# A change to a kernel

A Trainium2 kernel in raw Bass. Each change is traced through the code before it is run; then its result is given, and at the end why.

## The kernel

This version passes the check below. Parts that the changes do not touch are left out, as marked.

~~~python
import concourse.bass as bass
from concourse import mybir
from contextlib import ExitStack
import math
import numpy as np
P = 128
NS, NV, MU = 64, 96, 32
ROW = NS + NV
ROWA = ROW + 1
NW = 2 * NS + 2 * MU
EDGE_S = 8
OUTW = ROWA + MU
G = 4
SPARE = 8
RING = 48
X_RING = 48
GATHER_SEMS = 16
AHEAD = 60
TAIL = 10
HANDED = 2.0 ** -8
SLOTS = 4
CHUNK = 4
ROUNDS = 2
ZEROING = 3
BATCH = 7
LOADED = 3
STAGED = 4
Y_RING = 18
EPS = 1e-5
NEIGHBORS = 16.0
CONSTANTS = {
    "ident": (P, P), "weight": (P, 2 * P), "fc_w1": (2 * EDGE_S, 2 * NS), "fc_w2": (P, NW), "lin1_a": (P, ROW),
    "lin1_b": (NS, 2 * NS), "lin2_a": (P, NS + 1 + MU), "lin2_b": (P, OUTW), "sc_a": (P, ROW), "sc_b": (P, 2 * NS),
}
def batches_of(groups, first, last):
    sizes = first + [BATCH] * ((groups - sum(first) - sum(last)) // BATCH) + last
    starts = [sum(sizes[:b]) for b in range(len(sizes))]
    return list(zip(starts, sizes))
def wait(eng, sem, count):
    if count > 0:
        eng.wait_ge(sem, count)
def gnn_program(nc, xa, x_odd, x_last, src, dst, dst_rows, ea4, ea8t, constants, acc, out):
    fp32, i32 = mybir.dt.float32, mybir.dt.int32
    ALU, ACT = mybir.AluOpType, mybir.ActivationFunctionType
    NT = dst.shape[1]
    NPAIR = NT // 2
    NG = NT // G
    NODES = NT * P
    BATCHES = batches_of(NG, [2, BATCH - 2], [])
    NB = len(BATCHES)
    LOAD_OF = [(b, i) for b, (_, count) in enumerate(BATCHES) for i in range(count)]
    STATS = batches_of(NG, [], [4, BATCH - 4])
    NK = len(STATS)
    STAT_OF = [(k, i) for k, (_, count) in enumerate(STATS) for i in range(count)]
    TAIL_FIRST, TAIL_MIDDLE, TAIL_LAST = (STATS[NK - k][0] for k in (3, 2, 1))
    def after(k):
        g, count = STATS[k]
        return g + count
    def batch_rows(t, b):
        g, count = BATCHES[b]
        return t[g * G * P:(g + count) * G * P, :].rearrange("(p j) c -> p j c", p=P)
    def x_slot(pair):
        return (pair - NPAIR) % X_RING
    def group_rows(t, s):
        b, i = LOAD_OF[s]
        return batch_rows(t, b)[:, i * G:(i + 1) * G, :]
    ZEROS = acc.shape[0] // (SPARE * P)
    acc_z = acc.rearrange("(c p k) r -> c p (k r)", p=P, k=SPARE)
    with ExitStack() as ctx:
        def sb(name, shape, dt=fp32):
            return ctx.enter_context(nc.sbuf_tensor(name, shape, dt))
        def ps(name):
            return ctx.enter_context(nc.psum_tensor(name, [P, 512], fp32))
        def sem(name):
            return ctx.enter_context(nc.semaphore(name))
        constants_sb = sb("constants_sb", [P, constants.shape[1]])
        views, column = [], 0
        for rows, columns in CONSTANTS.values():
            views.append(constants_sb[0:rows, column:column + columns])
            column += columns
        ident_sb, weight_sb, fc_w1_sb, fc_w2_sb, lin1_a_sb, lin1_b_sb, lin2_a_sb, lin2_b_sb, sc_a_sb, sc_b_sb = views
        half_pi = sb("half_pi", [P, 1])
        back = sb("back", [P, 2])
        dst_f = sb("dst_f", [P, NT])
        spare_row = sb("spare_row", [P, NT], i32)
        to_spare = sb("to_spare", [P, NT])
        ea4_sb = sb("ea4_sb", [P, NT, 4])
        src_sb = sb("src_sb", [P, NT], i32)
        row_sb = sb("row_sb", [P, NT], i32)
        dst_i = row_sb
        is_last = sb("is_last", [P, NT])
        dstrow_sb = sb("dstrow_sb", [P, ROUNDS, 2 * CHUNK + 1, P], i32)
        CS_COLUMNS = LOADED * BATCH * G * ROWA
        shared = sb("shared", [P, CS_COLUMNS + Y_RING * G * ROW])
# ... lines 95 to 97 left out
        def edge(columns):
            nonlocal at
            at += columns
            return shared[:, at - columns:at]
        comb_sb = edge(RING * 2 * ROWA).rearrange("p (s j c) -> p s j c", s=RING, j=2)
        feat_sb = edge(SLOTS * 2 * OUTW).rearrange("p (s j c) -> p s j c", s=SLOTS, j=2)
# ... lines 104 to 106 left out
        q_sb = edge(SLOTS * 2 * 4).rearrange("p (s j c) -> p s j c", s=SLOTS, j=2)
        tm_sb = edge(2 * 3 * MU).rearrange("p (j d c) -> p j d c", j=2, d=3)
        ts_sb = edge(2 * MU).rearrange("p (j c) -> p j c", j=2)
        pa_sb = edge(2 * 2 * P).rearrange("p (s j c) -> p s j c", s=2, j=2)
# ... lines 111 to 115 left out
        shift_sb = edge(2 * 2).rearrange("p (s j) -> p s j", s=2)
        e8_sb = edge(ROUNDS * CHUNK * P)[0:2 * EDGE_S, :].rearrange("p (s k e) -> p s k e", s=ROUNDS, k=CHUNK)
        XL_COLUMNS = LOADED * BATCH * G * (ROW - P)
        x_shared = sb("x_shared", [P, XL_COLUMNS + LOADED * BATCH * G * ROWA])
# ... lines 120 to 123 left out
        xnt_sb = xnt_zeros[:, 0:2 * (G + 1) * P].rearrange("p (s c) -> p s c", s=2)
        zeros = xnt_zeros[:, 0:SPARE * ROWA]
        NJ = BATCH * G
        angles = sb("angles", [P, 3, NJ])
# ... lines 128 to 143 left out
        XTZ, FPT, OC, W = (ctx.enter_context(nc.psum_tensor(n, [P, 2, 512], fp32)) for n in ("XTZ", "FPT", "OC", "W"))
        XT, Z, F, PT, OUT, COMB = XTZ[:, 0, :], XTZ[:, 1, :], FPT[:, 0, :], FPT[:, 1, :], OC[:, 0, :], OC[:, 1, :]
# ... lines 146 to 152 left out
        weights_scaled = sem("weights_scaled")
        gathered = [sem(f"gathered{s}") for s in range(GATHER_SEMS)]
        src_in = sem("src_in")
        e8_in = [sem(f"e8_in{s}") for s in range(ROUNDS)]
        dstrow_in = [sem(f"dstrow_in{s}") for s in range(ROUNDS)]
        scattered = [sem(f"scattered{j}") for j in range(2)]
        xt_ready, z_ready, f_ready, w_ready = sem("xt_ready"), sem("z_ready"), sem("f_ready"), sem("w_ready")
        prodt_ready, out_ready, comb_ready = sem("prodt_ready"), sem("out_ready"), sem("comb_ready")
        h_done, xt_copied, f_copied, pt_copied = sem("h_done"), sem("xt_copied"), sem("f_copied"), sem("pt_copied")
        out_copied, comb_copied = sem("out_copied"), sem("comb_copied")
        q_done, prod_done, feat_done = sem("q_done"), sem("prod_done"), sem("feat_done")
        row_done = sem("row_done")
        tm_done, ts_done, vq_done, same_done, spare_done = (sem(n) for n in ("tm_done", "ts_done", "vq_done", "same_done", "spare_done"))
        last_done = sem("last_done")
        xn_in = [sem(f"xn_in{s}") for s in range(LOADED)]
# ... lines 168 to 180 left out
        def _(sp):
            sp.dma_start(src_sb[:, :], src).then_inc(src_in, 16)
            sp.dma_start(constants_sb[:, :], constants).then_inc(consts, 16)
            sp.wait_ge(zeroed_tile, 1)
            for c in range(ZEROS):
                wait(sp, acc_zeroed[c % ZEROING], c // ZEROING * 16)
                sp.dma_start(acc_z[c, :, :], zeros[:, :]).then_inc(acc_zeroed[c % ZEROING], 16)
            for z in range(ZEROING):
                sp.wait_ge(acc_zeroed[z], 16 * len(range(z, ZEROS, ZEROING)))
            def ring_free(columns):
                pairs = min(NPAIR, NPAIR - X_RING + -(-columns // (2 * ROWA)))
                sp.wait_ge(xt_ready, pairs)
                sp.wait_ge(q_done, pairs)
            def load_x_last(b):
                g, count = BATCHES[b]
                if b < LOADED:
                    ring_free((b + 1) * BATCH * G * (ROW - P))
                else:
                    over, groups = BATCHES[b - LOADED]
                    sp.wait_ge(xnt_ready, over + groups)
                sp.dma_start(xl_sb[:, b % LOADED, 0:count * P], batch_rows(x_last, b).rearrange("p j c -> p (j c)")
                             ).then_inc(xl_in[b % LOADED], 16)
            def load_x(b):
                g, count = BATCHES[b]
                if b < LOADED:
                    ring_free(XL_COLUMNS + (b * BATCH + count) * G * ROWA)
                else:
                    over, groups = BATCHES[b - LOADED]
                    sp.wait_ge(x_added, over + groups)
                    sp.wait_ge(xnt_ready, over + groups)
                    sp.wait_ge(triga_done, b - LOADED + 1)
                sp.dma_start(xn_sb[:, b % LOADED, 0:count * G, :], batch_rows(xa, b)).then_inc(xn_in[b % LOADED], 16)
            def load_acc(b):
                g, count = BATCHES[b]
                if b >= LOADED:
                    over, groups = BATCHES[b - LOADED]
                    sp.wait_ge(y_done, over + groups)
                sp.dma_start(cs_sb[:, b % LOADED, 0:count * G, :], batch_rows(acc, b)).then_inc(acc_in[b % LOADED], 16)
            def store(s):
                sp.wait_ge(norm_done, s + 1)
                if s >= TAIL_FIRST:
                    sp.wait_ge(norm_pool, s + 1 - TAIL_FIRST)
                if s >= TAIL_MIDDLE:
                    sp.wait_ge(norm_dve, s + 1 - TAIL_MIDDLE)
                sp.dma_start(group_rows(out, s), y_sb[:, s % Y_RING, :, :]).then_inc(stored[s % Y_RING], 16)
            for b in range(LOADED):
                load_x_last(b)
            load_x(0)
            load_x(1)
            for j in range(2):
                sp.wait_ge(scattered[j], 16 * NPAIR)
            load_acc(0)
            load_acc(1)
            load_x(2)
            load_acc(2)
            stores = 0
            for b in range(LOADED, NB):
                load_x(b)
                load_x_last(b)
                load_acc(b)
                g, count = BATCHES[b - 1]
                while stores < g - BATCH - 5:
                    store(stores)
                    stores += 1
            for s in range(stores, NG):
                if s != NG - 2:
                    store(s)
            for s in range(Y_RING):
                sp.wait_ge(stored[s], 16 * len(range(s, NG, Y_RING)))
        @block.gpsimd
        def _(pool):
            pool.memset(zeros[:, :], 0.0).then_inc(zeroed_tile, 1)
            pool.memset(half_pi[:, :], math.pi / 2).then_inc(prep, 1)
            pool.memset(back[:, :], 1.0 / HANDED).then_inc(prep, 1)
            pool.iota(spare_row[:, :], pattern=[[0, NPAIR], [P, 2]], base=NODES, channel_multiplier=1).then_inc(prep, 1)
            def gather(n):
                g, j = n // 2, n % 2
                sem_at, slot = g % GATHER_SEMS, x_slot(g)
                if j == 0:
                    if g >= X_RING:
                        pool.wait_ge(xt_ready, g - X_RING + 1)
                        pool.wait_ge(q_done, g - X_RING + 1)
                    if g >= GATHER_SEMS:
                        pool.wait_ge(gathered[sem_at], g // GATHER_SEMS * 32)
                pool.indirect_dma_start(
                    out=x_sb[:, slot, j * ROWA:(j + 1) * ROWA], out_offset=None, in_=(xa, x_odd)[j],
                    in_offset=bass.IndirectOffsetOnAxis(ap=src_sb[:, n:n + 1], axis=0),
                ).then_inc(gathered[sem_at], 16)
            def scatter(t):
                k, j = t // 2, t % 2
                if j == 0:
                    pool.wait_ge(row_done, k + 1)
                pool.wait_ge(comb_copied, t + 1)
                if k > 0:
                    pool.wait_ge(scattered[j], 16 * k)
                pool.indirect_dma_start(
                    out=acc, out_offset=bass.IndirectOffsetOnAxis(ap=row_sb[:, t:t + 1], axis=0),
                    in_=comb_sb[:, k % RING, j, :], in_offset=None, compute_op=ALU.add,
                ).then_inc(scattered[j], 16)
            pool.wait_ge(src_in, 16)
            for n in range(2 * AHEAD):
                gather(n)
            for z in range(ZEROING):
                pool.wait_ge(acc_zeroed[z], 16 * len(range(z, ZEROS, ZEROING)))
            left, over = NT - 2 * AHEAD, NT - 2 * TAIL
            for t in range(NT):
                scatter(t)
                if t < over:
                    for n in range(t * left // over, (t + 1) * left // over):
                        gather(2 * AHEAD + n)
            def multiply_angle(b):
                g, count = BATCHES[b]
                n, slot = count * G, b % LOADED
                pool.wait_ge(acc_in[slot], (b // LOADED + 1) * 16)
                pool.wait_ge(xn_in[slot], (b // LOADED + 1) * 16)
                if b:
                    pool.wait_ge(red_done, b)
                pool.tensor_tensor(out=angles[:, 0, 0:n], in0=cs_sb[:, slot, 0:n, ROW], in1=xn_sb[:, slot, 0:n, 0],
                                   op=ALU.mult).then_inc(multiplied, 1)
            def scale_trig(b):
                n = BATCHES[b][1] * G
                pool.wait_ge(trig_done, b + 1)
                if b >= 2:
                    over, groups = BATCHES[b - 2]
                    pool.wait_ge(y_done, over + groups)
                    pool.wait_ge(times_sine, over + groups)
                attr = xn_sb[:, b % LOADED, 0:n, 0]
                for h in range(2):
                    last = pool.tensor_tensor(out=trig_a[:, b % 2, h, 0:n], in0=trig[:, b % 2, h, 0:n], in1=attr, op=ALU.mult)
                last.then_inc(triga_done, 1)
            def conv_times_sine(g):
                b, i = LOAD_OF[g]
                rows = slice(i * G, (i + 1) * G)
                if i == 0:
                    pool.wait_ge(triga_done, b + 1)
                cs = cs_sb[:, b % LOADED, rows, 0:ROW]
                sine = trig_a[:, b % 2, 1, rows].rearrange("p (g o) -> p g o", o=1).to_broadcast([P, G, ROW])
                pool.tensor_tensor(out=cs, in0=cs, in1=sine, op=ALU.mult).then_inc(times_sine, 1)
            def add_x(g):
                b, i = LOAD_OF[g]
                rows = slice(i * G, (i + 1) * G)
                cs = cs_sb[:, b % LOADED, rows, 0:ROW]
                pool.wait_ge(times_sine, g + 1)
                pool.tensor_tensor(out=cs, in0=cs, in1=xn_sb[:, b % LOADED, rows, 1:ROWA], op=ALU.add).then_inc(x_added, 1)
            def normalize_tail(g):
                k, i = STAT_OF[g]
                pool.wait_ge(shift_done, k + 1)
                for j in (2, 3) if g < TAIL_MIDDLE else (2,) if g < TAIL_LAST else (1,):
                    n, y = i * G + j, y_sb[:, g % Y_RING, j, :]
                    last = pool.tensor_scalar(y, y, rstd_mean[:, k % STAGED, 0, n:n + 1], shift[:, k % STAGED, n:n + 1],
                                              ALU.mult, ALU.add)
                last.then_inc(norm_pool, 1)
# ... lines 333 to 348 left out
        def _(pe):
            pe.wait_ge(consts, 16)
            pe.wait_ge(weights_scaled, 1)
            def combine(t):
                e, j = t // 2, t % 2
                if j == 0:
                    pe.wait_ge(feat_done, e + 1)
                    pe.wait_ge(same_done, e + 1)
                wait(pe, comb_copied, t)
                out_rows = COMB[:, j * ROWA:(j + 1) * ROWA]
                last = nc.tensor.matmul(out_rows, same_sb[:, e % SLOTS, j, 0:P], feat_sb[:, e % SLOTS, j, 0:ROWA],
# ... lines 360 to 365 left out
            for k in range(-1, NPAIR + 4):
                e, d, c, a = k - 4, k - 2, k - 1, k + 1
                if 0 <= e < NPAIR:
                    combine(2 * e)
                if 0 <= d < NPAIR:
                    pe.wait_ge(pt_copied, d + 1)
                    wait(pe, out_copied, d)
                    for j in range(2):
                        o = j * OUTW
                        nc.tensor.matmul(OUT[:, o:o + OUTW], pt_sb[:, d % 2, (2 + j) * P:(3 + j) * P],
                                         lin2_b_sb[:, :], start=True, stop=False)
                        last = nc.tensor.matmul(OUT[:, o + NV:o + OUTW], pt_sb[:, d % 2, j * P:(j + 1) * P],
                                                lin2_a_sb[:, :], start=False, stop=True)
                    last.then_inc(out_ready, 1)
                if 0 <= e < NPAIR:
                    combine(2 * e + 1)
                if 0 <= c < NPAIR:
                    pe.wait_ge(prod_done, c + 1)
                    wait(pe, pt_copied, c)
                    for j in range(2):
                        nc.tensor.transpose(PT[:, j * P:(j + 1) * P], pa_sb[:, c % 2, j, :], ident_sb[:, :])
                    for j in range(2):
                        last = nc.tensor.transpose(PT[:, (2 + j) * P:(3 + j) * P], pb_sb[:, c % 2, j, :], ident_sb[:, :])
                    last.then_inc(prodt_ready, 1)
                if 0 <= k < NPAIR:
                    pe.wait_ge(xt_copied, k + 1)
                    wait(pe, f_copied, k)
                    for j in range(2):
                        nc.tensor.matmul(F[:, j * ROW:(j + 1) * ROW], xt_sb[:, k % 2, j * P:(j + 1) * P],
                                         lin1_a_sb[:, :], start=j == 0, stop=False)
                    last = nc.tensor.matmul(F[:, 0:2 * ROW].rearrange("p (j c) -> p j c", j=2)[:, :, 0:NS],
                                            xt_sb[0:NS, k % 2, 2 * P:3 * P],
                                            lin1_b_sb[:, :].rearrange("p (j c) -> p j c", j=2), start=False, stop=True)
                    last.then_inc(f_ready, 1)
                    pe.wait_ge(h_done, k + 1)
                    wait(pe, prod_done, k)
                    for j in range(2):
                        last = nc.tensor.matmul(W[:, j, 0:NW], h_sb[j * NS:(j + 1) * NS, k % 2, :],
                                                fc_w2_sb[j * NS:(j + 1) * NS, :], start=True, stop=True)
                    last.then_inc(w_ready, 1)
                if a < NPAIR:
                    chunk = a // CHUNK
                    pe.wait_ge(e8_in[chunk % ROUNDS], (chunk // ROUNDS + 1) * 16)
                    wait(pe, h_done, a)
                    nc.tensor.matmul(Z[:, 0:P], fc_w1_sb[:, :], e8_sb[:, chunk % ROUNDS, a % CHUNK, :],
                                     start=True, stop=True).then_inc(z_ready, 1)
                    pe.wait_ge(gathered[a % GATHER_SEMS], (a // GATHER_SEMS + 1) * 32)
                    wait(pe, xt_copied, a)
                    for b, column in enumerate((1, ROWA + ROW - P, 1 + P)):
                        last = nc.tensor.transpose(XT[:, b * P:(b + 1) * P], x_sb[:, x_slot(a), column:column + P],
                                                   ident_sb[:, :])
                    last.then_inc(xt_ready, 1)
            pe.wait_ge(xt_copied, NPAIR)
            pe.wait_ge(pt_copied, NPAIR)
            pe.wait_ge(prod_done, NPAIR)
            pe.wait_ge(comb_copied, NT)
            def transposes(g, b, i):
                if i == 0:
                    pe.wait_ge(xn_in[b % LOADED], (b // LOADED + 1) * 16)
                    pe.wait_ge(xl_in[b % LOADED], (b // LOADED + 1) * 16)
                if g >= 2:
                    pe.wait_ge(xnt_copied, g - 1)
                bank = xnt_banks[g % 2]
                for j in range(G):
                    nc.tensor.transpose(bank[:, 0, j * P:(j + 1) * P], xn_sb[:, b % LOADED, i * G + j, 1:1 + P], ident_sb[:, :])
                nc.tensor.transpose(bank[:, 1, 0:P], xl_sb[:, b % LOADED, i * P:(i + 1) * P], ident_sb[:, :]).then_inc(xnt_ready, 1)
            def self_connection(g):
                pe.wait_ge(xnt_copied, g + 1)
                if g >= 2:
                    pe.wait_ge(y_done, g - 1)
                banks, xnt = sc_banks[g % 2], xnt_sb[:, g % 2, :]
                for h in range(2):
# ... lines 438 to 455 left out
        def _(act):
            act.dma_start(dst_i[:, :], dst).then_inc(idx_in, 16)
            act.dma_start(ea4_sb[:, :, :], ea4).then_inc(idx_in, 16)
            def load_scalars(c):
                wait(act, z_ready, (c - ROUNDS + 1) * CHUNK)
                act.dma_start(e8_sb[:, c % ROUNDS, :, :], ea8t[c * CHUNK:(c + 1) * CHUNK, :, :].rearrange("k r e -> r k e")
                              ).then_inc(e8_in[c % ROUNDS], 16)
            def load_rows(c):
                wait(act, same_done, (c - ROUNDS + 1) * CHUNK)
                rows = dst_rows[2 * c * CHUNK:2 * (c + 1) * CHUNK + 1, :].rearrange("(o j) e -> o j e", o=1)
                act.dma_start(dstrow_sb[:, c % ROUNDS, :, :], rows.to_broadcast([P, 2 * CHUNK + 1, P])
                              ).then_inc(dstrow_in[c % ROUNDS], 16)
            def copy_combined(t):
                e, j = t // 2, t % 2
                act.wait_ge(comb_ready, t + 1)
                if j == 0:
                    act.wait_ge(last_done, e + 1)
                if e >= RING:
                    act.wait_ge(scattered[j], 16 * (e - RING + 1))
                nc.scalar.activation(comb_sb[:, e % RING, j, :], COMB[:, j * ROWA:(j + 1) * ROWA], ACT.Copy,
                                     scale=is_last[:, t:t + 1]).then_inc(comb_copied, 1)
            CHUNKS = NPAIR // CHUNK
            for c in range(ROUNDS):
                load_scalars(c)
                load_rows(c)
            for k in range(-1, NPAIR + 4):
                e, d, c, a = k - 4, k - 2, k - 1, k + 1
                if 0 <= e < NPAIR:
                    copy_combined(2 * e)
                if 0 <= d < NPAIR:
                    act.wait_ge(out_ready, d + 1)
                    wait(act, comb_ready, 2 * (d - SLOTS + 1))
                    nc.scalar.copy(feat_sb[:, d % SLOTS, :, :], OUT[:, 0:2 * OUTW].rearrange("p (j c) -> p j c", j=2)
                                   ).then_inc(out_copied, 1)
                if 0 <= e < NPAIR:
                    copy_combined(2 * e + 1)
                    if (e + 1) % CHUNK == 0 and (e + 1) // CHUNK + 1 < CHUNKS and (e + 1) // CHUNK + 1 >= ROUNDS:
                        load_rows((e + 1) // CHUNK + 1)
                if 0 <= c < NPAIR:
                    act.wait_ge(prodt_ready, c + 1)
                    wait(act, out_ready, c - 1)
                    nc.scalar.copy(pt_sb[:, c % 2, :], PT[:, :]).then_inc(pt_copied, 1)
                if 0 <= k < NPAIR:
                    act.wait_ge(f_ready, k + 1)
                    wait(act, prod_done, k - 1)
                    nc.scalar.copy(f_sb[:, k % 2, :, :], F[:, 0:2 * ROW].rearrange("p (j c) -> p j c", j=2)
                                   ).then_inc(f_copied, 1)
                if a < NPAIR:
                    act.wait_ge(z_ready, a + 1)
                    wait(act, w_ready, a - 1)
                    nc.scalar.activation(h_sb[:, a % 2, :], Z[:, 0:P], ACT.Silu, scale=1.0 / math.sqrt(8.0)
                                         ).then_inc(h_done, 1)
# ... lines 508 to 512 left out
            def copy_transposed(g):
                act.wait_ge(xnt_ready, g + 1)
                if g >= 2:
                    act.wait_ge(sc_ready, g - 1)
                nc.scalar.copy(xnt_sb[:, g % 2, :], xnt_banks[g % 2][:, :, :].rearrange("p h c -> p (h c)")[:, 0:(G + 1) * P]
                               ).then_inc(xnt_copied, 1)
            def sines(b):
                n = BATCHES[b][1] * G
                act.wait_ge(red_done, b + 1)
                if b >= 2:
                    act.wait_ge(triga_done, b - 1)
                nc.scalar.activation(redabs[:, 0:n], red[:, b % 2, 0:n], ACT.Abs).then_inc(abs_done, 1)
                nc.scalar.activation(trig[:, b % 2, 1, 0:n], red[:, b % 2, 0:n], ACT.Sin)
                act.wait_ge(abs_done, b + 1)
                nc.scalar.activation(trig[:, b % 2, 0, 0:n], redabs[:, 0:n], ACT.Sin,
                                     bias=half_pi[:, :], scale=-1.0).then_inc(trig_done, 1)
            def normalize(s):
                k, i = STAT_OF[s]
                act.wait_ge(shift_done, k + 1)
                y = y_sb[:, s % Y_RING, :, :]
                for j in range(G if s < TAIL_FIRST else 2 if s < TAIL_LAST else 1):
                    n = i * G + j
                    last = nc.scalar.activation(y[:, j, :], y[:, j, :], ACT.Identity, bias=shift[:, k % STAGED, n:n + 1],
                                                scale=rstd_mean[:, k % STAGED, 0, n:n + 1])
                last.then_inc(norm_done, 1)
# ... lines 538 to 541 left out
            for g in range(NG):
# ... lines 543 to 548 left out
                if normalized < ready:
                    normalize(normalized)
                    normalized += 1
                if i == min(4, BATCHES[b][1] - 2) and 1 <= b < NB - 1:
                    sines(b + 1)
            while normalized < NG:
# ... lines 555 to 562 left out
        def _(dve):
# ... lines 564 to 583 left out
            for k in range(NPAIR + 3):
                d = k - 3
                if d >= 0:
                    o = feat_sb[:, d % SLOTS, :, :]
                    dve.wait_ge(out_copied, d + 1)
                    nc.vector.tensor_tensor(
                        vq_sb[:, :, :, :],
                        o[:, :, ROWA:OUTW].rearrange("p j (c o) -> p j c o", o=1).to_broadcast([P, 2, MU, 3]),
                        q_sb[:, d % SLOTS, :, 1:4].rearrange("p j (o c) -> p j o c", o=1).to_broadcast([P, 2, MU, 3]),
                        ALU.mult).then_inc(vq_done, 1)
                    chunk = d // CHUNK
                    if d % CHUNK == 0:
                        dve.wait_ge(dstrow_in[chunk % ROUNDS], (chunk // ROUNDS + 1) * 16)
                    wait(dve, comb_ready, 2 * (d - SLOTS) + 3)
                    for j in range(2):
                        r = d % CHUNK * 2 + j
                        last = nc.vector.scalar_tensor_tensor(
                            same_sb[:, d % SLOTS, j, :], dstrow_sb[:, chunk % ROUNDS, r:r + 2, :].rearrange("p b e -> p (b e)"),
                            dst_f[:, 2 * d + j:2 * d + j + 1], weight_sb[:, :], ALU.is_equal, ALU.mult,
                            accum_out=later_cnt[:, d % 2, j:j + 1])
                    last.then_inc(same_done, 1)
                    dve.wait_ge(vq_done, d + 1)
                    nc.vector.tensor_tensor(o[:, :, 0:NV], o[:, :, 0:NV],
                                            vq_sb[:, :, :, :].rearrange("p j c o -> p j (c o)"),
                                            ALU.add).then_inc(feat_done, 1)
                if k < NPAIR:
                    dve.wait_ge(gathered[k % GATHER_SEMS], (k // GATHER_SEMS + 1) * 32)
                    nc.vector.tensor_tensor(q_sb[:, k % SLOTS, :, :], ea4_sb[:, 2 * k:2 * k + 2, :],
                                            x_sb[:, x_slot(k), 0:2 * ROWA:2 * ROWA - 1].rearrange(
                                                "p (j o) -> p j o", o=1).to_broadcast([P, 2, 4]),
                                            ALU.mult).then_inc(q_done, 1)
                if d >= 0:
                    dve.wait_ge(same_done, d + 1)
                    nc.vector.scalar_tensor_tensor(shift_sb[:, d % 2, :], later_cnt[:, d % 2, :], 1.0,
                                                   to_spare[:, 2 * d:2 * d + 2], ALU.is_gt, ALU.mult
                                                   ).then_inc(spare_done, 1)
                    nc.vector.scalar_tensor_tensor(is_last[:, 2 * d:2 * d + 2], later_cnt[:, d % 2, :], 2.0,
                                                   back[:, :], ALU.is_lt, ALU.mult).then_inc(last_done, 1)
                if k < NPAIR:
                    f, q = f_sb[:, k % 2, :, :], q_sb[:, k % SLOTS, :, :]
                    w = W[:, :, 0:NW]
                    dve.wait_ge(q_done, k + 1)
                    dve.wait_ge(f_copied, k + 1)
                    nc.vector.tensor_tensor(tm_sb[:, :, :, :], f[:, :, NS:ROW].rearrange("p j (d c) -> p j d c", d=3),
                                            q[:, :, 1:4].rearrange("p j (d o) -> p j d o", o=1).to_broadcast([P, 2, 3, MU]),
                                            ALU.mult).then_inc(tm_done, 1)
                if d >= 0:
                    dve.wait_ge(spare_done, d + 1)
                    nc.vector.tensor_tensor(row_sb[:, 2 * d:2 * d + 2], shift_sb[:, d % 2, :],
                                            dst_f[:, 2 * d:2 * d + 2], ALU.add).then_inc(row_done, 1)
                if k < NPAIR:
                    dve.wait_ge(w_ready, k + 1)
                    wait(dve, prodt_ready, k - 1)
                    for j in range(2):
                        nc.vector.scalar_tensor_tensor(pa_sb[:, k % 2, j, 0:NS], f[:, j, 0:NS], q[:, j, 0:1],
                                                       w[:, j, 0:NS], ALU.mult, ALU.mult)
                    dve.wait_ge(tm_done, k + 1)
                    nc.vector.tensor_reduce(ts_sb[:, :, :], tm_sb[:, :, :, :].rearrange("p j d c -> p j c d"),
                                            mybir.AxisListType.X, ALU.add).then_inc(ts_done, 1)
                    for j in range(2):
                        nc.vector.scalar_tensor_tensor(
                            pb_sb[:, k % 2, j, 0:NV].rearrange("p (d c) -> p d c", d=3),
                            f[:, j, NS:ROW].rearrange("p (d c) -> p d c", d=3), q[:, j, 0:1],
                            w[:, j, 2 * NS:2 * NS + MU].rearrange("p (o c) -> p o c", o=1).to_broadcast([P, 3, MU]),
                            ALU.mult, ALU.mult)
                    nc.vector.tensor_tensor(pa_sb[:, k % 2, :, NS:P], f[:, :, 0:NS], w[:, :, NS:2 * NS], ALU.mult)
                    dve.wait_ge(ts_done, k + 1)
                    nc.vector.tensor_tensor(pb_sb[:, k % 2, :, NV:P], ts_sb[:, :, :], w[:, :, 2 * NS + MU:NW],
                                            ALU.mult).then_inc(prod_done, 1)
            C1 = 6.28125
            C2 = 2.0 * math.pi - C1
            MAGIC = 1.5 * 2.0 ** 23
            PI = 3.1415925
            ANGLE_LINKS, MOMENT_LINKS = 4, 15
            X = mybir.AxisListType.X
            def by_group(t, count):
                return t[:, 0:count * G].rearrange("p (i j) -> p i j", j=G)
            def twice(t, count):
                return t.rearrange("p i (j o) -> p i j o", o=1).to_broadcast([P, count, G, 2])
            def angle(b):
                count = BATCHES[b][1]
# ... lines 665 to 680 left out
                if b >= 2:
                    dve.wait_ge(trig_done, b - 1)
                nc.vector.tensor_scalar(by_group(red[:, b % 2, :], count), rd, -PI, PI, ALU.max, ALU.min).then_inc(red_done, 1)
                yield
            def moments_of(k):
# ... lines 686 to 756 left out
            def mean_shift(k):
                n = STATS[k][1] * G
                dve.wait_ge(root_done, k + 1)
                dve.wait_ge(mean_done, k + 1)
                if k >= STAGED:
                    dve.wait_ge(norm_done, after(k - STAGED))
                nc.vector.tensor_reduce(shift[:, k % STAGED, 0:n], rstd_mean[:, k % STAGED, :, 0:n].rearrange("p r n -> p n r"),
                                        X, ALU.mult).then_inc(shift_done, 1)
# ... lines 765 to 779 left out
            def stats_tile(g, j):
                k, i = STAT_OF[g]
                if j == 0:
                    dve.wait_ge(y_done, g + 1)
                tile = nc.vector.bn_stats(stats[:, k % 2, i * G + j, 0:6], y_sb[:, g % Y_RING, j, :])
                if j == G - 1:
                    tile.then_inc(stats_done, 1)
            def normalize_tail(g, tiles):
                k, i = STAT_OF[g]
                dve.wait_ge(shift_done, k + 1)
                for j in tiles:
                    n = i * G + j
                    y = y_sb[:, g % Y_RING, j, :]
                    last = nc.vector.tensor_scalar(y, y, rstd_mean[:, k % STAGED, 0, n:n + 1], shift[:, k % STAGED, n:n + 1],
                                                   ALU.mult, ALU.add)
                last.then_inc(norm_dve, 1)
# ... lines 796 to 805 left out
                    if g == after(k) + 1:
                        behind = moments_of(k)
                for j in range(G):
                    if g < NG:
                        y_tile(g, j)
                    next(behind, None)
                for j in range(G):
                    if g:
                        stats_tile(g - 1, j)
                    next(behind, None)
                    next(ahead, None)
                for _ in ahead:
                    pass
                for k in range(NK - 2):
                    if g == after(k) + 3:
                        mean_shift(k)
            for _ in behind:
                pass
            mean_shift(NK - 2)
            for _ in moments_of(NK - 1):
                pass
            mean_shift(NK - 1)
            for g in range(TAIL_MIDDLE, NG):
                normalize_tail(g, (3,) if g < TAIL_LAST else (2, 3))
def layouts(x, src, dst, edge_attr_4, edge_attr_8, node_vec1, sc_w0, sc_w1, lin1_w0, lin1_w1, fc_w1,
            fc_w2, lin2_w0, lin2_w1, lin3_w, tiles):
    n, e = x.shape[0], src.shape[0]
    rows = tiles * P
    f32 = np.float32
    xa = np.zeros((rows, ROWA), f32)
    xa[:n, 0], xa[:n, 1:1 + NV], xa[:n, 1 + NV:] = node_vec1[:, 0], x[:, NS:], x[:, :NS]
    src_p = np.zeros(rows, np.int32)
    src_p[:e] = src
    dst_p = np.full(rows, n, np.int32)
    dst_p[:e] = dst
    ea4 = np.zeros((rows, 4), f32)
    ea4[:e] = edge_attr_4
    ea8 = np.zeros((rows, EDGE_S), f32)
    ea8[:e] = edge_attr_8
    def by_component(w, rows_grouped, cols_grouped):
        u, c = w.shape
        m = np.zeros((u, 3, c, 3), f32)
        for d in range(3):
            m[:, d, :, d] = w
        if rows_grouped:
            m = m.transpose(1, 0, 2, 3).reshape(3 * u, c, 3)
        else:
            m = m.reshape(3 * u, c, 3)
        if cols_grouped:
            m = m.transpose(0, 2, 1)
        return np.ascontiguousarray(m.reshape(3 * u, 3 * c))
    lin2_a = np.zeros((P, NS + 1 + MU), f32)
    lin2_a[:NS, :NS] = lin2_w0[:NS]
    lin2_a[:NS, NS] = lin3_w[:NS, 0]
    lin2_a[NS:, NS + 1:] = lin2_w1[:NS]
    lin2_b = np.zeros((P, OUTW), f32)
    lin2_b[:NV, :NV] = by_component(lin2_w1[NS:], True, False)
    lin2_b[NV:, NV:ROW] = lin2_w0[NS:]
    lin2_b[NV:, ROW] = lin3_w[NS:, 0]
    sc_a = np.zeros((P, ROW), f32)
    sc_a[:NV, :NV] = by_component(sc_w1, False, False)
    sc_a[NV:, NV:] = sc_w0[:P - NV]
    lin1_a = np.zeros((P, ROW), f32)
    lin1_a[:NV, NS:] = by_component(lin1_w1, False, True)
    lin1_a[NV:, :NS] = lin1_w0[:P - NV]
    def two_tiles(w):
        m = np.zeros((2 * w.shape[0], 2 * w.shape[1]), f32)
        m[:w.shape[0], :w.shape[1]] = m[w.shape[0]:, w.shape[1]:] = w
        return m
    order = np.arange(P)
    values = {
        "fc_w1": two_tiles(fc_w1),
        "fc_w2": np.concatenate([fc_w2, fc_w2]),
        "lin1_a": lin1_a,
        "lin1_b": two_tiles(lin1_w0[P - NV:]),
        "lin2_a": lin2_a,
        "lin2_b": lin2_b,
        "sc_a": sc_a,
        "sc_b": np.concatenate([two_tiles(sc_w0[P - NV:])] * 2),
        "ident": np.eye(P, dtype=f32),
        "weight": np.concatenate([np.triu(np.ones((P, P))), np.full((P, P), HANDED)], axis=1).astype(f32),
    }
    constants = np.concatenate([np.pad(values[name], ((0, P - shape[0]), (0, 0)))
                                for name, shape in CONSTANTS.items()], axis=1)
    return {
        "xa": xa,
        "x_odd": np.concatenate([xa[:, 1 + P:], xa[:, 1:1 + P], xa[:, :1]], axis=1),
        "x_last": np.ascontiguousarray(xa[:, 1 + P:]),
        "src": src_p.reshape(P, tiles),
        "dst": dst_p.reshape(P, tiles),
        "dst_rows": np.concatenate([dst_p.reshape(P, tiles).T, np.full((1, P), -1, np.int32)]),
        "ea4": ea4.reshape(P, tiles, 4),
        "ea8t": np.ascontiguousarray(ea8.reshape(P, tiles // 2, 2, EDGE_S).transpose(1, 2, 3, 0)
                                     ).reshape(tiles // 2, 2 * EDGE_S, P),
        "constants": constants,
    }
def kernel(x, src, dst, edge_attr_4, edge_attr_8, node_vec1, L0_gnn_sc_w0, L0_gnn_sc_w1, L0_gnn_lin1_w0,
           L0_gnn_lin1_w1, L0_gnn_fc_w1, L0_gnn_fc_w2, L0_gnn_lin2_w0, L0_gnn_lin2_w1, L0_gnn_lin3_w):
    import concourse.bacc as bacc
    from concourse.bass_utils import run_bass_kernel_spmd
    n = x.shape[0]
    tiles = -(-max(n + 1, src.shape[0]) // (P * 2 * G)) * 2 * G
    arrays = layouts(*(np.asarray(a) for a in (
        x, src, dst, edge_attr_4, edge_attr_8, node_vec1, L0_gnn_sc_w0, L0_gnn_sc_w1, L0_gnn_lin1_w0,
        L0_gnn_lin1_w1, L0_gnn_fc_w1, L0_gnn_fc_w2, L0_gnn_lin2_w0, L0_gnn_lin2_w1, L0_gnn_lin3_w)), tiles)
    nc = bacc.Bacc("TRN2", target_bir_lowering=False, num_devices=1)
    args = {k: nc.dram_tensor(k, a.shape, mybir.dt.from_np(a.dtype), kind="ExternalInput").ap()
            for k, a in arrays.items()}
    args["acc"] = nc.dram_tensor("acc", [(tiles + SPARE) * P, ROWA], mybir.dt.float32, kind="Internal").ap()
    args["out"] = nc.dram_tensor("out", [tiles * P, ROW], mybir.dt.float32, kind="ExternalOutput").ap()
    gnn_program(nc, **args)
    r = run_bass_kernel_spmd(nc, [arrays], core_ids=[0])
    got = r.results[0]["out"][:n]
    return np.concatenate([got[:, NV:], got[:, :NV]], axis=1)
~~~

## The check

Each version is built for the chip and then run in the instruction-level simulator with its race detector on. The run must end, and the outputs must be finite and agree with the reference within bounds. A version can fail by a data race, a semaphore race, a deadlock, NaN or inf, wrong values, a read of memory that it has not written, or a refusal by the build. The simulator fills memory that was never written with NaN and refuses most reads of bytes that still belong to an earlier tile.

## Change 1, to the kernel above

~~~diff
--- before.py
+++ after.py
@@ -39,7 +39,7 @@
 def wait(eng, sem, count):
     if count > 0:
         eng.wait_ge(sem, count)
-def gnn_program(nc, xa, x_odd, x_last, src, dst, dst_rows, ea4, ea8t, constants, acc, out):
+def gnn_program(nc, edge_tiles, xa, x_odd, x_last, src, dst, dst_rows, ea4, ea8t, constants, acc, out):
     fp32, i32 = mybir.dt.float32, mybir.dt.int32
     ALU, ACT = mybir.AluOpType, mybir.ActivationFunctionType
     NT = dst.shape[1]
@@ -64,6 +64,9 @@
     def group_rows(t, s):
         b, i = LOAD_OF[s]
         return batch_rows(t, b)[:, i * G:(i + 1) * G, :]
+    def wait_gathered(eng, pair):
+        tiles = len(range(2 * pair, min(2 * pair + 2, edge_tiles)))
+        eng.wait_ge(gathered[pair % GATHER_SEMS], pair // GATHER_SEMS * 32 + tiles * 16)
     ZEROS = acc.shape[0] // (SPARE * P)
     acc_z = acc.rearrange("(c p k) r -> c p (k r)", p=P, k=SPARE)
     with ExitStack() as ctx:
@@ -228,7 +231,8 @@
             load_x(0)
             load_x(1)
             for j in range(2):
-                sp.wait_ge(scattered[j], 16 * NPAIR)
+                sp.wait_ge(scattered[j], 16 * len(range(j, edge_tiles, 2)))
+            sp.wait_ge(comb_copied, NT)
             load_acc(0)
             load_acc(1)
             load_x(2)
@@ -282,12 +286,13 @@
                 gather(n)
             for z in range(ZEROING):
                 pool.wait_ge(acc_zeroed[z], 16 * len(range(z, ZEROS, ZEROING)))
-            left, over = NT - 2 * AHEAD, NT - 2 * TAIL
-            for t in range(NT):
-                scatter(t)
+            left, over = edge_tiles - 2 * AHEAD, NT - 2 * TAIL
+            for t in range(0, NT, 2):
                 if t < over:
-                    for n in range(t * left // over, (t + 1) * left // over):
+                    for n in range(t * left // over, (t + 2) * left // over):
                         gather(2 * AHEAD + n)
+                for u in range(t, min(t + 2, edge_tiles)):
+                    scatter(u)
             def multiply_angle(b):
                 g, count = BATCHES[b]
                 n, slot = count * G, b % LOADED
@@ -390,6 +395,7 @@
                 if 0 <= k < NPAIR:
                     pe.wait_ge(xt_copied, k + 1)
                     wait(pe, f_copied, k)
+                    wait(pe, tm_done, k)
                     for j in range(2):
                         nc.tensor.matmul(F[:, j * ROW:(j + 1) * ROW], xt_sb[:, k % 2, j * P:(j + 1) * P],
                                          lin1_a_sb[:, :], start=j == 0, stop=False)
@@ -409,7 +415,7 @@
                     wait(pe, h_done, a)
                     nc.tensor.matmul(Z[:, 0:P], fc_w1_sb[:, :], e8_sb[:, chunk % ROUNDS, a % CHUNK, :],
                                      start=True, stop=True).then_inc(z_ready, 1)
-                    pe.wait_ge(gathered[a % GATHER_SEMS], (a // GATHER_SEMS + 1) * 32)
+                    wait_gathered(pe, a)
                     wait(pe, xt_copied, a)
                     for b, column in enumerate((1, ROWA + ROW - P, 1 + P)):
                         last = nc.tensor.transpose(XT[:, b * P:(b + 1) * P], x_sb[:, x_slot(a), column:column + P],
@@ -607,7 +613,7 @@
                                             vq_sb[:, :, :, :].rearrange("p j c o -> p j (c o)"),
                                             ALU.add).then_inc(feat_done, 1)
                 if k < NPAIR:
-                    dve.wait_ge(gathered[k % GATHER_SEMS], (k // GATHER_SEMS + 1) * 32)
+                    wait_gathered(dve, k)
                     nc.vector.tensor_tensor(q_sb[:, k % SLOTS, :, :], ea4_sb[:, 2 * k:2 * k + 2, :],
                                             x_sb[:, x_slot(k), 0:2 * ROWA:2 * ROWA - 1].rearrange(
                                                 "p (j o) -> p j o", o=1).to_broadcast([P, 2, 4]),
@@ -621,10 +627,11 @@
                                                    back[:, :], ALU.is_lt, ALU.mult).then_inc(last_done, 1)
                 if k < NPAIR:
                     f, q = f_sb[:, k % 2, :, :], q_sb[:, k % SLOTS, :, :]
+                    f_ps = F[:, 0:2 * ROW].rearrange("p (j c) -> p j c", j=2)
                     w = W[:, :, 0:NW]
                     dve.wait_ge(q_done, k + 1)
                     dve.wait_ge(f_copied, k + 1)
-                    nc.vector.tensor_tensor(tm_sb[:, :, :, :], f[:, :, NS:ROW].rearrange("p j (d c) -> p j d c", d=3),
+                    nc.vector.tensor_tensor(tm_sb[:, :, :, :], f_ps[:, :, NS:ROW].rearrange("p j (d c) -> p j d c", d=3),
                                             q[:, :, 1:4].rearrange("p j (d o) -> p j d o", o=1).to_broadcast([P, 2, 3, MU]),
                                             ALU.mult).then_inc(tm_done, 1)
                 if d >= 0:
@@ -828,20 +835,20 @@
             for g in range(TAIL_MIDDLE, NG):
                 normalize_tail(g, (3,) if g < TAIL_LAST else (2, 3))
 def layouts(x, src, dst, edge_attr_4, edge_attr_8, node_vec1, sc_w0, sc_w1, lin1_w0, lin1_w1, fc_w1,
-            fc_w2, lin2_w0, lin2_w1, lin3_w, tiles):
+            fc_w2, lin2_w0, lin2_w1, lin3_w, tiles, edge_tiles):
     n, e = x.shape[0], src.shape[0]
     rows = tiles * P
     f32 = np.float32
     xa = np.zeros((rows, ROWA), f32)
     xa[:n, 0], xa[:n, 1:1 + NV], xa[:n, 1 + NV:] = node_vec1[:, 0], x[:, NS:], x[:, :NS]
-    src_p = np.zeros(rows, np.int32)
-    src_p[:e] = src
-    dst_p = np.full(rows, n, np.int32)
-    dst_p[:e] = dst
-    ea4 = np.zeros((rows, 4), f32)
-    ea4[:e] = edge_attr_4
-    ea8 = np.zeros((rows, EDGE_S), f32)
-    ea8[:e] = edge_attr_8
+    def by_tile(values, fill):
+        padded = np.full((P * edge_tiles,) + values.shape[1:], fill, values.dtype)
+        padded[:e] = values
+        whole = np.full((P, tiles) + values.shape[1:], fill, values.dtype)
+        whole[:, :edge_tiles] = padded.reshape((P, edge_tiles) + values.shape[1:])
+        return whole
+    src_p, dst_p = by_tile(src.astype(np.int32), 0), by_tile(dst.astype(np.int32), n)
+    ea4, ea8 = by_tile(edge_attr_4, 0), by_tile(edge_attr_8, 0)
     def by_component(w, rows_grouped, cols_grouped):
         u, c = w.shape
         m = np.zeros((u, 3, c, 3), f32)
@@ -891,10 +898,10 @@
         "xa": xa,
         "x_odd": np.concatenate([xa[:, 1 + P:], xa[:, 1:1 + P], xa[:, :1]], axis=1),
         "x_last": np.ascontiguousarray(xa[:, 1 + P:]),
-        "src": src_p.reshape(P, tiles),
-        "dst": dst_p.reshape(P, tiles),
-        "dst_rows": np.concatenate([dst_p.reshape(P, tiles).T, np.full((1, P), -1, np.int32)]),
-        "ea4": ea4.reshape(P, tiles, 4),
+        "src": src_p,
+        "dst": dst_p,
+        "dst_rows": np.concatenate([dst_p.T, np.full((1, P), -1, np.int32)]),
+        "ea4": ea4,
         "ea8t": np.ascontiguousarray(ea8.reshape(P, tiles // 2, 2, EDGE_S).transpose(1, 2, 3, 0)
                                      ).reshape(tiles // 2, 2 * EDGE_S, P),
         "constants": constants,
@@ -905,15 +912,16 @@
     from concourse.bass_utils import run_bass_kernel_spmd
     n = x.shape[0]
     tiles = -(-max(n + 1, src.shape[0]) // (P * 2 * G)) * 2 * G
+    edge_tiles = -(-src.shape[0] // P)
     arrays = layouts(*(np.asarray(a) for a in (
         x, src, dst, edge_attr_4, edge_attr_8, node_vec1, L0_gnn_sc_w0, L0_gnn_sc_w1, L0_gnn_lin1_w0,
-        L0_gnn_lin1_w1, L0_gnn_fc_w1, L0_gnn_fc_w2, L0_gnn_lin2_w0, L0_gnn_lin2_w1, L0_gnn_lin3_w)), tiles)
+        L0_gnn_lin1_w1, L0_gnn_fc_w1, L0_gnn_fc_w2, L0_gnn_lin2_w0, L0_gnn_lin2_w1, L0_gnn_lin3_w)), tiles, edge_tiles)
     nc = bacc.Bacc("TRN2", target_bir_lowering=False, num_devices=1)
     args = {k: nc.dram_tensor(k, a.shape, mybir.dt.from_np(a.dtype), kind="ExternalInput").ap()
             for k, a in arrays.items()}
     args["acc"] = nc.dram_tensor("acc", [(tiles + SPARE) * P, ROWA], mybir.dt.float32, kind="Internal").ap()
     args["out"] = nc.dram_tensor("out", [tiles * P, ROW], mybir.dt.float32, kind="ExternalOutput").ap()
-    gnn_program(nc, **args)
+    gnn_program(nc, edge_tiles, **args)
     r = run_bass_kernel_spmd(nc, [arrays], core_ids=[0])
     got = r.results[0]["out"][:n]
     return np.concatenate([got[:, NV:], got[:, :NV]], axis=1)
~~~

### Trace

1. The hunks in order.
- `gnn_program` takes `edge_tiles`.
- `wait_gathered` is new: a per-pair target on `gathered[pair % 16]`.
- SP: the final `scattered` counts become 16 per real tile of parity j, and `sp.wait_ge(comb_copied, NT)` is added before `load_acc(0)`.
- Pool: `left` uses `edge_tiles`; the loop steps by two, gathers first, then scatters only `u < edge_tiles`.
- PE: `wait(pe, tm_done, k)` before the F matmuls; gather wait replaced.
- DVE: gather wait replaced; the `tm_sb` product reads bank F through `f_ps` instead of `f_sb`.
- Host: `by_tile` lays edges out as P x `edge_tiles`, padded to P x `tiles`; `kernel` passes `edge_tiles`.

2. Sizes. `BATCHES` covers NG only if NG is a multiple of 7, since 2+5 plus sevens must sum to it. NT is also a multiple of 8, so NT is a multiple of 56, and the old `2 * AHEAD` = 120 gathers need NT at least 120. Take NT = 168, NPAIR = 84, NG = 42 as the example. The input sizes are not printed. With edges filling most of the last block, `edge_tiles` lies in 161..168; take 165, an odd case.

3. Pool gathers. left = 165-120 = 45, over = 148. t=0: range(0, 90//148=0), none. t=2: range(0, 180//148=1), n=120. t=74: range(22, 76*45//148=23), n=142. t=146: the end is 148*45//148 = 45, last n = 164. Ranges meet end to end and every real tile is gathered once. `over` is even, so the step of two lands on it. Pair 82 gets only n=164 (j=0); pair 83 gets none.

4. Wait targets. Pair 82: sem 2, 5*32+16 = 176. Increments on sem 2: pairs 2,18,34,50,66 give 160, then 16: 176, met exactly by the one gather. Pool has already waited for 160 before issuing it, so no other increment can fill the count. Pair 83: sem 3, target 160, given by pairs 3..67. Closed, provided no pair less than full precedes another on the same semaphore. That would need 16 or more pairs of padding, which arises only if nodes far outnumber edges. The printed lines do not give that ratio; it stays a reservation.

5. What do ungathered slots hold? `x_slot(83)` = 47, last filled by pair 35; the upper half of slot 46 by pair 34. Both gathers were awaited long before by PE and DVE, so the bytes are written and finite. ea4 is 0 for these tiles, so `q_sb` is 0, and every product (`q[:, j, 0:1]` or `tm_sb` via q) except `pa_sb[..., NS:P]` carries q directly. Does that one escape?

6. `pa_sb[:, k % 2, :, NS:P]` = f times w with no q. w comes from h = Silu(Z), and ea8 is 0, so Z = 0, Silu(0) = 0, W = 0. The product is 0. Padding features are zero and finite. Their dst is n, an accumulator row outside `[:n]`, and they are not scattered.

7. Handing over. `same_sb` compares tile t with t and t+1; a match in t+1 makes `later_cnt` exceed 1 and sends the row to a spare row. Would the last real tile 164 hand real rows to a tile no longer scattered? Tile 165 has dst = n everywhere, so only padding entries of tile 164 match. With no padding tiles the -1 row of `dst_rows` follows. Real rows stay with the last real tile. Part of `combine` is left out; nothing in it is changed. The denser column stride only changes which edges share a tile, and the duplicate test is computed from the same new `dst_p`.

8. Scatter order. scatter(t) still waits `row_done`, `comb_copied` t+1 and its own parity's previous DMA. Scatters t and t+1 may overlap, and step 7 keeps their rows apart except for spares, which are `NODES + p + 128*j`, distinct by parity. Skipping tail tiles leaves `scattered[0]` = 16*83 and `scattered[1]` = 16*82, which match `len(range(j, 165, 2))`.

9. Does gathering first deadlock with the rings? Before scatter pair K, the gathers reach about pair 60+0.3(K+1) and wait `xt_ready` and `q_done` near 13+0.3K. The comb ring stalls ACT only at pair K+48. At K=0, q for pair 12 needs comb about pair 8; at K=37, gather 142 is pair 71 and needs 24. At K=73, pair 82 needs 35. No cycle. ACT's largest ring wait is e=83: 16*36, long available.

10. SP waits and overlays. `load_acc` overwrites the start of `shared`. The skipped tiles' comb rows are written by ACT with no scatter to cover them; `comb_copied` NT covers those writes. PE reads of `feat_sb` and `same_sb` precede `comb_ready`, hence `comb_copied`. The accumulator in DRAM is complete through `scattered`.

11. Something is lost, though: Pool's `row_done` wait for pair 83. Can SP's load hit `shift_sb` before that read? The views of cs and y and the start of `at` are in left-out lines 95 to 97. By the sizes, cs takes 3*28*161 = 13524 columns and `comb_sb` alone takes 48*322 = 15456, the first piece allocated. With cs at column 0 and `at` from 0, as `ring_free` shows for the sister buffer with its XL part first, `shift_sb` lies in the y part. y is first written after DVE's edge loop, by all appearances by DVE's own `y_tile`. Under that layout no DMA reaches it. `row_sb` and `dst_f` are separate tensors. The other operands of that pair are read before `last_done` on DVE, with semaphores after them.

12. F in PSUM. `f_ps` columns 64..159 and 224..319 lie in one 2 KiB bank, the same layout as `f_sb`. The other input `q` is in SBUF, so only one tensor input comes from PSUM, which the Trainium skill's page "PSUM — Partial Sum Buffer" allows. That page also makes simultaneous access to one bank by two engines an error. ACT's read of F is finished (`f_copied` k+1) before DVE's. PE's next write at iteration k waits `tm_done` k, so pairs 0..k-1 have been read. k=0 has no wait and no reader; k=1 waits 1; k=83 waits 83. ACT's next read follows `f_ready`. PT is FPT's other bank.

13. Cycle through the new PE wait? In iteration k PE has already waited `prod_done` c+1 = k, and DVE issues tm before prod and waits `tm_done` for it. The new wait is met by then. After the loop `prod_done` NPAIR covers the last F read before the banks are reused.

14. Host shapes. `src_p` is (P, tiles); `dst_p.T` concatenates to (tiles+1, P); ea8 reshapes to (P, tiles//2, 2, 8). `padded` has P*`edge_tiles` rows, at least e. Dtypes stay int32 and the attributes' own. Legal.

15. Weighing. The riskiest new access is DVE's read of F beside ACT and PE, closed by `dve.wait_ge(f_copied, k + 1)` and `wait(pe, tm_done, k)`. The remaining reservations are the unseen placement of `shift_sb` (step 11) and an input with far more nodes than edges (step 4). Neither is shown by the printed lines. A pass is expected.

Verdict before the run: it passes the check (chance of passing: 83 in 100).

### Result

The version passed the check. It also gave the right result on a Trainium2 chip.

## Why change 1 passed

A near version failed with a data race:

~~~text
RaceCondition: Single-core race (core 0)
WRITE(shared) without proper synchronization with prior op READ(shared) which is PE instruction #4115, but this WRITE is only synchronized with PE instructions through #4113. The current op is SDMA packets on HWDGE queue of SP (qSPDynamicHW) engines 0,1,2,3,4,5,6,7,8,9,10,11,12,13,14,15 (#57 on engine 0).
Prior Instruction I-12034 :  PE Matmult out=[dt.float32@OC_set+673:[[1024, 128], [1, 161]]] in=[dt.float32@shared_set+966:[[25044, 128], [1, 161]], dt.float32@shared_set+22856:[[25044, 128], [1, 128]]] start_tensor_calc=False stop_tensor_calc=True tile_size=(128, 128) tile_position=(0, 0)  update:S[comb_ready]++1
[cut]
~~~

From that version to this one:

~~~diff
--- before.py
+++ after.py
@@ -233,4 +233,5 @@
             for j in range(2):
                 sp.wait_ge(scattered[j], 16 * len(range(j, edge_tiles, 2)))
+            sp.wait_ge(comb_copied, NT)
             load_acc(0)
             load_acc(1)
@@ -395,4 +396,5 @@
                     pe.wait_ge(xt_copied, k + 1)
                     wait(pe, f_copied, k)
+                    wait(pe, tm_done, k)
                     for j in range(2):
                         nc.tensor.matmul(F[:, j * ROW:(j + 1) * ROW], xt_sb[:, k % 2, j * P:(j + 1) * P],
@@ -626,8 +628,9 @@
                 if k < NPAIR:
                     f, q = f_sb[:, k % 2, :, :], q_sb[:, k % SLOTS, :, :]
+                    f_ps = F[:, 0:2 * ROW].rearrange("p (j c) -> p j c", j=2)
                     w = W[:, :, 0:NW]
                     dve.wait_ge(q_done, k + 1)
                     dve.wait_ge(f_copied, k + 1)
-                    nc.vector.tensor_tensor(tm_sb[:, :, :, :], f[:, :, NS:ROW].rearrange("p j (d c) -> p j d c", d=3),
+                    nc.vector.tensor_tensor(tm_sb[:, :, :, :], f_ps[:, :, NS:ROW].rearrange("p j (d c) -> p j d c", d=3),
                                             q[:, :, 1:4].rearrange("p j (d o) -> p j d o", o=1).to_broadcast([P, 2, 3, MU]),
                                             ALU.mult).then_inc(tm_done, 1)
~~~

The change stops scattering tiles at or above `edge_tiles`, so the `scattered` counts no longer cover the last tiles, which PE and ACT still process. `comb_sb` and `cs_sb` share the start of `shared`, and `load_acc(0)` overwrites it.

The message fits the last tile. Its `shared` row is 25044 columns, 13524 + 11520. If `combine` issues two matmuls per tile (part of it is left out), PE issues 21 instructions per pair, and 196 pairs make 4116, so #4115 lies at the very end of the edge loop. Its output at 673 = 512 + 161 is the odd half of `COMB`. Its 161-wide input at 966 = 3*322 is `comb_sb` slot 3, even half, and pair 195 has slot 3. The matmul itself is in left-out lines.

The load was ordered only through #4113, the last matmul of tile 390. That fits `edge_tiles` = 391, where the scatter waits cover tile 390 but nothing covers tile 391. Before the change, `sp.wait_ge(scattered[j], 16 * NPAIR)` covered it.

`sp.wait_ge(comb_copied, NT)` closes this. ACT increments `comb_copied` for tile 391 only after `comb_ready` 392, so both PE's read and ACT's write of `comb_sb` precede the load.

The deciding rule is in code and message: every other engine's read and write of bytes that a DMA reuses must be covered by a wait. Damage from the near version on a chip: not run.

The trace in hindsight. The forecast was right. Step 10 decided it: "`comb_copied` NT covers those writes". It also carried PE's reads through `comb_ready`, but named only `feat_sb` and `same_sb`; the reported read is of `comb_sb`, by a left-out line, and the same chain covers it. Step 11 took `at` from 0 and left the y writer unseen; the offset 966 fits the first, and the pass leaves no reported race on the second. Step 2's NT = 168 was an example; the message fits NT = 392. Step 4's doubt about 16 or more padding pairs does not arise at `edge_tiles` = 391, which leaves one padding tile.

To carry over. When a change skips the last DMAs of a loop, check which waits on their semaphore also ordered other engines' reads and writes of the buffer that is reused next. Follow the compute for the skipped tiles to its last semaphore and see that the reusing load waits for it.
